# A change to a kernel

A Trainium2 kernel in raw Bass. Each change is traced through the code before it is run; then its result is given, and at the end why.

## The inputs

From the reference program:

~~~python
kernel_name = 'mk_seq_preln_d2_jaxref_r4_515e0a'
~~~

The reference program's inputs, by name, type and shape:

~~~text
L0_attn_x: float32 [4, 1024, 256]
L0_attn_W_in: float32 [256, 1024]
L0_attn_W_A: float32 [512, 16]
L0_attn_W_B: float32 [512, 16]
L0_attn_W_C: float32 [512, 16]
L0_attn_W_out: float32 [512, 256]
L0_attn_norm_w: float32 [512]
L0_ffn_gate_w: float32 [8, 256]
L0_ffn_gate_b: float32 [8]
L0_ffn_w1: float32 [8, 256, 512]
L0_ffn_b1: float32 [8, 512]
L0_ffn_w2: float32 [8, 512, 256]
L0_ffn_b2: float32 [8, 256]
L1_attn_W_qkv: float32 [768, 256]
L1_attn_W_o: float32 [256, 256]
L1_ffn_Wr: float32 [256, 16]
L1_ffn_Wg: float32 [16, 256, 128]
L1_ffn_Wu: float32 [16, 256, 128]
L1_ffn_Wd: float32 [16, 128, 256]
L1_ffn_Sg: float32 [256, 256]
L1_ffn_Su: float32 [256, 256]
L1_ffn_Sd: float32 [256, 256]
~~~

## The kernel

This version passes the check below. Parts that the changes do not touch are left out, as marked.

~~~python
import concourse.bass as bass
from concourse import mybir
from contextlib import ExitStack
FP32 = mybir.dt.float32
FP32R = mybir.dt.float32r
BF16 = mybir.dt.bfloat16
U32 = mybir.dt.uint32
ALU = mybir.AluOpType
ACT = mybir.ActivationFunctionType
AXX = mybir.AxisListType.X
P = 128
H = P // 2
BATCH, SEQ, DM = 4, 1024, 256
TOK = BATCH * SEQ
NT = TOK // P
TPB = SEQ // P
# ... lines 17 to 112 left out
def front(nc, sb, pb, sem, c, x_in, w_in_dram, w_abc_dram, w_out_dram, norm_w_dram, x1_dram, w_gate_dram, gate_b_dram,
          gathered, kept, E, fetch):
    ident, mhalf, one, neg_one, causal4 = c["ident"], c["mhalf"], c["one"], c["neg_one"], c["causal4"]
    B4, C = BATCH, TPB
# ... lines 117 to 236 left out
    def of_chunk(tile, ch):
        return tile[:].rearrange("p (b k) i -> p b k i", k=C)[:, :, ch, :]
    def live(ch):
        return 0 <= ch < C
    with nc.Block(no_gpsimd_drain=True) as block:
        @block.sync
        def _(sp):
# ... lines 244 to 262 left out
            for ch in range(C):
                store(ch)
                if ch + 3 < C:
# ... lines 266 to 273 left out
            for s in range(2):
                sp.wait_ge(x1_stored[s], 16 * (C // 2))
            sp.wait_ge(padded, 32 * E)
        @block.gpsimd
        def _(pool):
# ... lines 279 to 316 left out
            for k in range(C + 3):
# ... lines 318 to 345 left out
            for s in range(2):
                pool.wait_ge(scattered[s], 32 * B4 * (C // 2))
        @block.vector
        def _(dve):
# ... lines 350 to 415 left out
                nc.vector.scalar_tensor_tensor(out=state[:], in0=state[:], scalar=decay[:, q % 2:q % 2 + 1],
                                               in1=ps_s[:].rearrange("p b t -> p (b t)"), op0=ALU.mult,
                                               op1=ALU.add).then_inc(state_ready, 1)
            def measure_x1(q, b):
                n = B4 * q + b
                r_norm_chain.at(n)
                dve.wait_ge(x1_ready, n + 1)
                r_norm_chain.link(nc.vector.bn_stats(r_stats[:, b, :], x1[:, q % 2, b, :]))
                r_norm_chain.step(nc.vector.bn_aggr(r_mean_var[:, b, :], r_stats[:, b, :]))
            def spread_x1(r):
                r_norm_chain.wait()
                nc.vector.tensor_scalar(r_var_eps[:], r_mean_var[:, :, 1], LN_EPS, None, ALU.add).then_inc(r_var_ready, 1)
            def normalise_x1(r, b):
                if b == 0:
                    dve.wait_ge(r_rstd_ready, r + 1)
                    wait(dve, scattered[r % 2], 32 * B4 * (r // 2))
                nc.vector.tensor_scalar(r_xn[:, r % 2, b, :], x1[:, r % 2, b, :], r_mean_var[:, b, 0:1],
                                        r_rstd[:, b:b + 1], ALU.subtract, ALU.mult).then_inc(r_xn_ready, 1)
            def sort(r):
                sort_chain.at(r)
                dve.wait_ge(logits_done, r + 1)
                nc.vector.tensor_tensor(logits[:], ps_logits, gate_b[:].unsqueeze(1).broadcast_to([P, B4, E]),
                                        ALU.add).then_inc(logits_taken, 1)
                dve.wait_ge(logits_taken, r + 1)
                for b in range(B4):
                    sort_chain.step(nc.vector.max(best[:, b, :], logits[:, b, :]))
                sort_chain.wait()
                wait(dve, exp_ready, r)
                nc.vector.tensor_tensor(shifted[:], best[:], best[:, :, 0:1].broadcast_to([P, B4, E]),
                                        ALU.subtract).then_inc(shifted_ready, 1)
            def choose(r):
                top_chain.at(r)
                for b in range(B4):
                    top_chain.step(nc.vector.max_index(best_at[:, b, :], best[:, b, :], logits[:, b, :]))
                top_chain.wait()
                top_chain.link(nc.vector.tensor_copy(best_f[:], best_at[:, :, 0:2]))
                nc.vector.tensor_copy(of_chunk(best_all, r), best_f[:]).then_inc(kept_ready, 1)
                top_chain.link(nc.vector.tensor_tensor(hot[:].rearrange("p b i e -> p (b i) e"),
                                                       experts[:].unsqueeze(1).broadcast_to([P, 2 * B4, E]),
                                                       best_f[:].rearrange("p b i -> p (b i)").unsqueeze(2).broadcast_to([P, 2 * B4, E]),
                                                       ALU.is_equal))
                wait(dve, rank_done, r)
                nc.vector.tensor_tensor(both[:, 0:B4], hot[:, :, 0, :], hot[:, :, 1, :], ALU.add).then_inc(both_ready, 1)
            def weights(r):
                soft_chain.at(r)
                dve.wait_ge(exp_ready, r + 1)
                soft_chain.link(nc.vector.reduce_sum(total[:], expd[:], AXX))
                soft_chain.link(nc.vector.reciprocal(inv[:], total[:]))
                nc.vector.tensor_tensor(of_chunk(prob_all, r), expd[:, :, 0:2], inv[:].unsqueeze(2).broadcast_to([P, B4, 2]),
                                        ALU.mult).then_inc(kept_ready, 1)
            def place(u):
                place_chain.at(u)
                dve.wait_ge(rank_done, u + 1)
                wait(dve, row_ready, 2 * u)
                nc.vector.tensor_tensor(row[:], free_row[:].unsqueeze(1).broadcast_to([P, B4, E]),
                                        ps_rank[:, 0:B4 * E].rearrange("p (b e) -> p b e", e=E), ALU.add).then_inc(row_ready, 1)
                dve.wait_ge(row_ready, 2 * u + 1)
                nc.vector.tensor_tensor(free_row[:], free_row[:], ps_rank[:, B4 * E:(B4 + 1) * E], ALU.add).then_inc(row_ready, 1)
                place_chain.link(nc.vector.tensor_tensor(hot_row[:], hot[:], row[:].unsqueeze(2).broadcast_to([P, B4, 2, E]), ALU.mult))
                place_chain.link(nc.vector.reduce_sum(pos_f[:], hot_row[:], AXX))
                wait(dve, scattered[u % 2], 32 * B4 * (u // 2))
                nc.vector.tensor_copy(pos[:, u % 2], pos_f[:]).then_inc(pos_ready, 1)
                nc.vector.tensor_copy(of_chunk(pos_f_all, u), pos_f[:]).then_inc(kept_ready, 1)
            measure_x(0)
            for b in range(B4):
                normalise_x(0, b)
            dve.wait_ge(w_out_loaded, 32)
            for j in range(KI):
                nc.vector.tensor_scalar(w_out[:, j, :], w_out[:, j, :], norm_w[:, j:j + 1], None, ALU.mult).then_inc(w_steps, 1)
            dve.wait_ge(c["ready"], 6)
            dve.wait_ge(zeroed, 8)
            dve.wait_ge(set_up, 10)
            dve.wait_ge(w_gate_loaded, 32)
            for k in range(C + 3):
                q, r, u = k - 1, k - 2, k - 3
                if live(q):
                    operands(q)
                if live(q - 1) and live(q):
                    update_state(q - 1)
                if live(r):
# ... lines 496 to 502 stand in the diff
                if live(q):
                    keep_scores(q)
                if live(r):
                    for b in range(B4):
# ... lines 507 to 513 stand in the diff
                if live(k + 1):
                    measure_x(k + 1)
                if live(q):
                    sum_squares(q, 1)
                if live(k + 1):
                    normalise_x(k + 1, 0)
                if live(q):
                    mean_square(q, 0)
                if live(k + 1):
                    normalise_x(k + 1, 1)
                if live(k):
                    gate(k, 3)
                if live(q):
                    add(q, 0)
# ... lines 528 to 534 stand in the diff
                    sum_squares(q, 2)
# ... lines 536 to 554 stand in the diff
            nc.vector.tensor_copy(pad_row[:], free_row[0:1, :]).then_inc(list_ready, 1)
            chain.link(nc.vector.tensor_tensor(count[:], free_row[:], region[:], ALU.subtract))
            chain.link(nc.vector.tensor_scalar(count_i[:], count[:], float(P - 1), None, ALU.add))
            chain.link(nc.vector.tensor_scalar(count_i[:], count_i[:], P.bit_length() - 1, None, ALU.logical_shift_right))
            chain.link(nc.vector.tensor_copy(n_tiles[:], count_i[:]))
            chain.step(nc.vector.tensor_scalar(room[:], n_tiles[:], -float(P), float(CAP), ALU.mult, ALU.add))
            chain.link(nc.vector.tensor_tensor_scan(end[:], one_e[:], n_tiles[:], 0.0, ALU.mult, ALU.add))
            chain.link(nc.vector.tensor_scalar(passed[:, 0], end[:], place_no[:], None, ALU.is_le))
            chain.link(nc.vector.tensor_tensor(passed[:, 1], passed[:, 0], room[:], ALU.mult))
            chain.link(nc.vector.reduce_sum(sums_of[:], passed[:], AXX))
            nc.vector.tensor_scalar(entry[:, 0:1], sums_of[:, 0:1], float(E - 1), None, ALU.min).then_inc(entry_ready, 1)
            nc.vector.scalar_tensor_tensor(out=entry[:, 1:2], in0=place_no[:], scalar=float(P), in1=sums_of[:, 1:2], op0=ALU.mult,
                                           op1=ALU.add).then_inc(entry_ready, 1)
            chain.link(nc.vector.tensor_tensor(moved[:], end[:], n_tiles[:], ALU.subtract))
            chain.link(nc.vector.scalar_tensor_tensor(out=moved[:], in0=moved[:], scalar=float(P), in1=region[:], op0=ALU.mult, op1=ALU.subtract))
            dve.wait_ge(list_done, 1)
            nc.vector.tensor_copy(tile_list[:], ps_list[0:1, :, 0:n_list]).then_inc(list_ready, 1)
            dve.wait_ge(kept_ready, 3 * C)
            dve.wait_ge(list_ready, 2)
        @block.scalar
        def _(act):
            def copy_x(k, b):
                n = B4 * k + b
                act.wait_ge(tx_done, n + 1)
                wait(act, xz_done, 2 * (n - 1))
                nc.scalar.activation(xnt[:, n % 2], ps_ta[:, 0:KD, :], ACT.Copy).then_inc(xnt_ready, 1)
            def gate_a(k, b):
                n = B4 * k + b
                act.wait_ge(xz_done, 2 * n + 1)
                wait(act, gated_ready, n - 1)
                nc.scalar.activation(sig_a[:, n % 2, :], ps_h[0][:], ACT.Sigmoid).then_inc(sig_ready, 1)
            def gate_z(k, b):
                n = B4 * k + b
                act.wait_ge(xz_done, 2 * n + 2)
                wait(act, xi_ready, n - 1)
                nc.scalar.activation(sig_z[:, n % 2, :], ps_h[1][:], ACT.Sigmoid).then_inc(sig_ready, 1)
            def copy_xi(k, b):
                n = B4 * k + b
                act.wait_ge(xit_done, n + 1)
                wait(act, abc_done, n - 1)
                nc.scalar.activation(xit[:, n % 2], ps_ta[:], ACT.Copy).then_inc(xit_ready, 1)
            def copy_abc(k, b):
                n = B4 * k + b
                act.wait_ge(abc_done, n + 1)
                wait(act, bx_ready, 5 * (k - 1))
                nc.scalar.activation(abc[:, k % 2, b, :], ps_abc, ACT.Copy).then_inc(abc_ready, 1)
            def exp_a(q):
                act.wait_ge(clipped, q + 1)
                wait(act, cum_done, q)
                nc.scalar.activation(ea[:, :, 0:NS], a_clip[:], ACT.Exp).then_inc(ea_ready, 1)
            def soften(u):
                act.wait_ge(shifted_ready, u + 1)
                wait(act, kept_ready, 3 * u)
                nc.scalar.activation(expd[:], shifted[:], ACT.Exp).then_inc(exp_ready, 1)
            def exp_sums(q):
                act.wait_ge(cum_done, q + 1)
                wait(act, bx_ready, 5 * q)
                wait(act, state_ready, q - 1)
                nc.scalar.activation(e_inv[:].rearrange("p b n -> p (b n)"), ps_cum[:, 0:S4], ACT.Exp,
                                     scale=-1.0).then_inc(exps_ready, 1)
                nc.scalar.activation(e_all[:].rearrange("p i b n -> p (i b n)"), ps_cum[:, S4:5 * S4],
                                     ACT.Exp).then_inc(exps_ready, 1)
                nc.scalar.activation(decay[:, q % 2:q % 2 + 1], ps_cum[:, 5 * S4:5 * S4 + 1], ACT.Exp).then_inc(exps_ready, 1)
            def copy_bxt(q):
                act.wait_ge(bxt_done, q + 1)
                wait(act, s_done, q)
                nc.scalar.activation(bxt[:], ps_tb[:, 0, :], ACT.Copy).then_inc(bxt_ready, 1)
            def copy_c0(q):
                act.wait_ge(c0_done, q + 1)
                nc.scalar.activation(c0t[:], ps_tb[:], ACT.Copy).then_inc(c0_ready, 1)
            def copy_c1(q):
                act.wait_ge(c1_done, q + 1)
                nc.scalar.activation(c1t[:], ps_tb[:, :, H:P], ACT.Copy).then_inc(c1_ready, 1)
            def copy_cp(q):
                act.wait_ge(cp_done, q + 1)
                wait(act, y_done, B4 * q)
                nc.scalar.activation(cpt[:], ps_tb[:], ACT.Copy).then_inc(cp_ready, 1)
            def take(q, b):
                n = B4 * q + b
                act.wait_ge(y_done, n + 1)
# ... lines 635 to 644 left out
            for k in range(C + 3):
# ... lines 646 to 704 left out
        def _(pe):
# ... lines 706 to 823 left out
            def weigh(r, half):
                if half == 0:
                    pe.wait_ge(r_xnt_ready, 2 * r + 2)
                    if live(r + 2):
                        pe.wait_ge(abc_ready, B4 * (r + 2) + 2)
                    elif r + 2 == C:
                        pe.wait_ge(exps_ready, 3 * C)
                    else:
                        pe.wait_ge(logits_taken, r)
                elif live(r + 2):
                    pe.wait_ge(abc_ready, B4 * (r + 3))
                else:
                    wait(pe, row_ready, 2 * r)
                for b in range(half * 2, half * 2 + 2):
                    for kd in range(KD):
                        last = nc.tensor.matmul(ps_logits[:, b, :], r_xnt[:, kd, b, :], w_gate[:, kd, :],
                                                start=(kd == 0), stop=(kd == KD - 1))
                if half == 1:
                    last.then_inc(logits_done, 1)
            def rank(u):
                pe.wait_ge(both_ready, u + 1)
                if live(u + 3):
                    pe.wait_ge(abc_ready, B4 * (u + 3) + 2)
                elif u + 3 > C:
                    pe.wait_ge(logits_taken, u + 1)
                tiles = both[:].rearrange("p b e -> p (b e)")
                nc.tensor.matmul(ps_rank, earlier[:], tiles, start=True, stop=False)
                for j in range(1, B4 + 1):
                    last = nc.tensor.matmul(ps_rank[:, j * E:], all_ones[:], tiles[:, 0:(B4 + 1 - j) * E], start=False, stop=(j == B4))
                last.then_inc(rank_done, 1)
            pe.wait_ge(c["ready"], 6)
            turn_x(0, 0)
            pe.wait_ge(w_in_loaded, 16)
            for k in range(C + 3):
                q, r, u = k - 1, k - 2, k - 3
                if live(k):
                    go_in(k, 0, 0)
                if live(q):
                    turn_bx(q)
                if live(k):
                    turn_x(k, 1)
                    go_in(k, 0, 1)
                if live(q):
                    turn_c0(q)
                if live(k):
                    go_in(k, 1, 0)
                if live(q):
                    turn_c1(q)
                if live(k):
                    go_in(k, 1, 1)
                    turn_xi(k, 0)
                if live(q):
                    score(q)
                    turn_cp(q)
                if live(k):
                    turn_x(k, 2)
                    if k == 0:
                        pe.wait_ge(w_abc_loaded, 16)
                    states(k, 0)
                    go_in(k, 2, 0)
                if live(q):
                    if q == 0:
                        pe.wait_ge(w_steps, KI)
                    scan(q, 0)
                if live(k):
                    turn_xi(k, 1)
                    go_in(k, 2, 1)
                    turn_x(k, 3)
                if live(r):
                    turn_x1(r, 0)
                if live(q):
                    scan(q, 1)
                if live(k):
                    states(k, 1)
                if live(q):
                    go_out(q, 0)
                if live(r):
                    turn_x1(r, 1)
                if live(k):
                    go_in(k, 3, 0)
                    turn_xi(k, 2)
# ... lines 905 to 912 stand in the diff
                    states(k, 2)
                if live(q):
                    go_out(q, 1)
                if live(k):
                    turn_xi(k, 3)
                if live(q):
                    scan(q, 3)
                if live(k):
# ... lines 921 to 928 stand in the diff
                    cumulate(k)
                if live(q):
                    go_out(q, 3)
                if live(q + 1) and live(q):
                    new_state(q)
            pe.wait_ge(entry_ready, 2)
            for i in range(2):
                last = nc.tensor.matmul(ps_list[0:1, i, :], entry[:, i:i + 1], ident[:], start=True, stop=True)
            last.then_inc(list_done, 1)
RING = 6
def run_experts(nc, sb, pb, sem, c, name, E, gathered, outputs, kept, up, down, weights, late, by_row=False):
    ident = c["ident"]
    n_list = 2 * NT + E - 1
    width, w_up, b_up = up
    blocks, w_down, b_down = down
    hidden = blocks * P
    relu = b_up is not None
    tiles = kept["tiles"]
    x_t = sb(name + "x_t", [P, RING, gathered.shape[1]])
    xt = sb(name + "xt", [P, 2, KD, P])
    h = sb(name + "h", [P, 2, hidden])
    ht = sb(name + "ht", [P, 2, blocks, P])
    y = sb(name + "y", [P, RING, DM])
    if by_row:
        place, spare = sb(name + "place", [P, n_list], U32), sb(name + "spare", [P, n_list])
        place_taken, spare_ready = sem(name + "place_taken"), sem(name + "spare_ready")
    if not relu:
        sig = sb(name + "sig", [P, 2, hidden])
        act_g = sb(name + "act_g", [P, 2, hidden])
    ps_x = pb(name + "ps_x", [P, KD, P])
    ps_h = [pb(f"{name}ps_h{s}", [P, width]) for s in range(2)]
    ps_ht = [pb(f"{name}ps_ht{s}", [P, blocks, P]) for s in range(2)]
    ps_y = [pb(f"{name}ps_y{s}", [P, DM]) for s in range(2)]
    x_loaded = [sem(f"{name}x_loaded{s}") for s in range(RING)]
    stored = [sem(f"{name}stored{s}") for s in range(RING)]
    xt_done, xt_ready, h_done, sig_ready, gated, h_ready, ht_done, ht_ready, y_done, y_ready = (sem(name + n) for n in (
        "xt_done", "xt_ready", "h_done", "sig_ready", "gated", "h_ready", "ht_done", "ht_ready", "y_done", "y_ready"))
    def entries(eng, t, what, top):
        n = min(4, n_list - t)
        return nc.values_load_multi_w_load_instructions(
            tiles[0:1, what, t:t + n], engines=[eng.engine], min_val=0, max_val=top,
            skip_runtime_bounds_check_because="every entry of the list is a minimum with this bound, or made from one")[1]
    def live(t):
        return 0 <= t < n_list
    with nc.Block(no_gpsimd_drain=True) as block:
        @block.sync
        def _(sp):
            row = {}
            def load(t):
                if t % 4 == 0:
                    row.update(enumerate(entries(sp, t, 1, E * CAP + (E - 1) * P), t))
                wait(sp, xt_done, t - RING + 1)
                if by_row:
                    wait(sp, place_taken, t - RING + 1)
                sp.dma_start(x_t[:, t % RING, :], gathered[bass.ds(row[t], P), :]).then_inc(x_loaded[t % RING], 16)
            for t in range(n_list):
                load(t)
        if by_row:
            @block.gpsimd
            def _(pool):
                def send(t):
                    pool.wait_ge(place_taken, t + 1)
                    pool.wait_ge(y_ready, t + 1)
                    nc.gpsimd.indirect_dma_start(out=outputs[:, :], out_offset=bass.IndirectOffsetOnAxis(ap=place[:, t:t + 1], axis=0),
                                                 in_=y[:, t % RING, :], in_offset=None).then_inc(stored[t % RING], 16)
                nc.gpsimd.iota(spare[:], pattern=[[P, n_list]], base=2 * TOK, channel_multiplier=1,
                               allow_small_or_imprecise_dtypes=True).then_inc(spare_ready, 1)
                for t in range(n_list):
                    send(t)
                for s in range(RING):
                    pool.wait_ge(stored[s], 16 * len(range(s, n_list, RING)))
        @block.tensor
        def _(pe):
            expert = {}
            def look_up(t):
                expert.update(enumerate(entries(pe, t, 0, E - 1), t))
            def turn_x(t):
                pe.wait_ge(x_loaded[t % RING], 16 * (t // RING) + 16)
                wait(pe, xt_ready, t)
                for j in range(KD):
# ... lines 1009 to 1031 left out
            pe.wait_ge(*weights)
# ... lines 1033 to 1044 left out
        def _(dve):
# ... lines 1046 to 1065 left out
            def take_place(t):
                dve.wait_ge(x_loaded[t % RING], 16 * (t // RING) + 16)
                nc.vector.tensor_tensor(place[:, t:t + 1], x_t[:, t % RING, DM:DM + 1], spare[:, t:t + 1], ALU.min).then_inc(place_taken, 1)
            dve.wait_ge(*weights)
# ... lines 1070 to 1109 left out
def run_wide_experts(nc, sb, pb, sem, c, E, gathered, outputs, kept, w1_dram, b1_turned, w_down, b_down, weights, late):
# ... lines 1111 to 1135 left out
    def live(t):
        return 0 <= t < n_list
    with nc.Block(no_gpsimd_drain=True) as block:
# ... lines 1139 to 1155 left out
        def _(pe):
# ... lines 1157 to 1182 left out
            pe.wait_ge(*weights)
# ... lines 1184 to 1193 left out
        def _(dve):
# ... lines 1195 to 1206 left out
            dve.wait_ge(*weights)
# ... lines 1208 to 1284 left out
    def live(g):
        return 0 <= g < groups
# ... lines 1287 to 1517 left out
def attention(nc, sb, pb, sem, c, q_first, k_first, first_loaded, qkt_dram, v_dram, heads_dram, inv_dram, fetch):
# ... lines 1519 to 1555 left out
    chunks, place, diagonals = [], {}, []
    for n, together in enumerate(order):
        pieces, col = [], 0
        for kc, h in together:
            q0, width = region[kc, h]
            pieces.append((kc, q0, col, width))
            place[kc, h] = (n, n * STC + col, q0)
# ... lines 1563 to 1605 left out
    def live(p):
        return 0 <= p < pairs
    with nc.Block(no_gpsimd_drain=True) as block:
# ... lines 1609 to 1741 left out
        def _(pe):
# ... lines 1743 to 1773 left out
            def average(p, r):
# ... lines 1775 to 1778 left out
                pe.wait_ge(exp_ready, NX * p + max(NST * head + place[kc, q0 // STC][0] + 1 for head, kc, q0, *_ in steps))
# ... lines 1780 to 1782 left out
                for g, (head, kc, q0, width, col) in enumerate(steps):
                    _, at, first = place[kc, q0 // STC]
# ... lines 1785 to 1817 left out
def back(nc, sb, pb, sem, c, E, heads_dram, inv_dram, res_dram, gathered, w_o_dram, w_gate_dram, total, xnt,
# ... lines 1819 to 1888 left out
    def live(g):
        return 0 <= g < NG
# ... lines 1891 to 1896 left out
    with nc.Block(no_gpsimd_drain=True) as block:
# ... lines 1898 to 1968 left out
        def _(dve):
# ... lines 1970 to 1997 left out
            def choose(g):
                tiles = range(g * G, (g + 1) * G)
                these = slice(g * G, (g + 1) * G)
                dve.wait_ge(logits_done, g + 1)
                nc.vector.tensor_copy(logits[:, these, :], ps_logits[g % 2]).then_inc(logits_taken, 1)
                top_chain.at(g)
                dve.wait_ge(logits_taken, g + 1)
                for t in tiles:
                    top_chain.step(nc.vector.max(best[:, t, :], logits[:, t, :]))
                top_chain.wait()
                for j, t in enumerate(tiles):
                    top_chain.step(nc.vector.max_index(best_at[:, j, :], best[:, t, :], logits[:, t, :]))
                top_chain.wait()
                top_chain.link(nc.vector.tensor_copy(best_all[:, these, :], best_at[:, :, 0:2]))
                top_chain.link(nc.vector.tensor_tensor(hot[:].rearrange("p j i e -> p (j i) e"),
                                                       experts[:].unsqueeze(1).broadcast_to([P, 2 * G, E]),
                                                       best_all[:, these, :].rearrange("p j i -> p (j i)").unsqueeze(2).broadcast_to([P, 2 * G, E]),
                                                       ALU.is_equal))
                wait(dve, rank_done, g)
                nc.vector.tensor_tensor(both[:, 0:G], hot[:, :, 0, :], hot[:, :, 1, :], ALU.add).then_inc(both_ready, 1)
# ... lines 2018 to 2029 left out
            def place(g):
                place_chain.at(g)
                dve.wait_ge(rank_done, g + 1)
                wait(dve, row_ready, 2 * g)
                nc.vector.tensor_tensor(row[:], free_row[:].unsqueeze(1).broadcast_to([P, G, E]),
                                        ps_rank[:, 0:G * E].rearrange("p (j e) -> p j e", e=E), ALU.add).then_inc(row_ready, 1)
                dve.wait_ge(row_ready, 2 * g + 1)
                nc.vector.tensor_tensor(free_row[:], free_row[:], ps_rank[:, G * E:(G + 1) * E], ALU.add).then_inc(row_ready, 1)
                place_chain.link(nc.vector.tensor_tensor(hot_row[:], hot[:], row[:].unsqueeze(2).broadcast_to([P, G, 2, E]), ALU.mult))
                place_chain.link(nc.vector.reduce_sum(pos_f_all[:, g * G:(g + 1) * G, :], hot_row[:], AXX))
                nc.vector.tensor_copy(pos[:, g * G:(g + 1) * G, :], pos_f_all[:, g * G:(g + 1) * G, :]).then_inc(pos_ready, 1)
# ... lines 2041 to 2043 left out
            for tick in range(NG + 3):
# ... lines 2045 to 2049 left out
                if live(tick - 3):
                    place(tick - 3)
                if adding(tick) is not None:
                    add_shared(adding(tick))
                if live(tick - 2):
                    choose(tick - 2)
# ... lines 2056 to 2117 left out
        def _(pe):
# ... lines 2119 to 2133 left out
            def weigh(g):
                pe.wait_ge(xt_ready, g + 1)
                wait(pe, logits_taken, g - 1)
                for j in range(G):
                    for kd in range(KD):
                        last = nc.tensor.matmul(ps_logits[g % 2][:, j, :], xnt[:, kd, (g * G + j) * P:(g * G + j + 1) * P], w_gate[:, kd, :],
                                                start=(kd == 0), stop=(kd == KD - 1))
                last.then_inc(logits_done, 1)
            def rank(g):
                pe.wait_ge(both_ready, g + 1)
                tiles = both[:].rearrange("p j e -> p (j e)")
                nc.tensor.matmul(ps_rank, earlier[:], tiles, start=True, stop=False)
                for j in range(1, G + 1):
                    last = nc.tensor.matmul(ps_rank[:, j * E:], all_ones[:], tiles[:, 0:(G + 1 - j) * E], start=False, stop=(j == G))
                last.then_inc(rank_done, 1)
# ... lines 2149 to 2170 left out
            for tick in range(NG + 3):
# ... lines 2172 to 2175 left out
                if live(tick - 3):
                    rank(tick - 3)
                if going_up(tick) is not None:
                    go_up(going_up(tick))
                if live(tick - 1):
                    if tick == 1:
                        pe.wait_ge(w_loaded, 16)
                    weigh(tick - 1)
# ... lines 2184 to 2189 left out
def finish(nc, sb, pb, sem, c, outputs, kept, total, xnt, weights, out_dram):
    w_up, w_down, w_loaded = weights
# ... lines 2192 to 2211 left out
    def live(k):
        return 0 <= k < NS
# ... lines 2214 to 2306 left out
def build(nc, x, w_in, w_abc, w_out, norm_w, gate_w, gate_b, w1, b1, w2, b2, w_qkv, w_o, rope, w_route, w_gu, w_d,
# ... lines 2308 to 2335 left out
    with ExitStack() as whole:
# ... lines 2337 to 2341 left out
        with ExitStack() as first:
# ... lines 2343 to 2346 left out
            with ExitStack() as weights:
                wsb = lambda n, s, d=FP32: weights.enter_context(nc.sbuf_tensor(n, s, d))
# ... lines 2349 to 2416 left out
def load_shared(eng, weights, sg, su, sd):
    w_up, w_down, loaded = weights
# ... lines 2419 to 2461 left out
~~~

## The check

Each version is built for the chip and then run in the instruction-level simulator with its race detector on. The run must end, and the outputs must be finite and agree with the reference within bounds. A version can fail by a data race, a semaphore race, a deadlock, NaN or inf, wrong values, a read of memory that it has not written, or a refusal by the build. The simulator fills memory that was never written with NaN and refuses most reads of bytes that still belong to an earlier tile. The race detector takes semaphore waits and drains, with what follows from them, as order. Queue order serves between TensorE's matmuls and transposes, except in the row-tile case below; on another engine it does not order a compute instruction's write after an earlier compute instruction's read, whatever the distance. It also counts as data races, when nothing orders them, two engines on one PSUM bank and 32-partition quadrant, reads included; two matmuls from different row tiles of one tiling mode into one bank and quadrant; and two Pool instructions in which different Q7 cores both read or both write the same 16 partitions, the cores being counted from each operand's start partition. A wait on an engine's compute instruction covers its earlier compute instructions. Most reads of SBUF or PSUM bytes last written under another tensor's name are refused, padding included.

## Change 1, to the kernel above

~~~diff
--- before.py
+++ after.py
@@ -496,7 +496,7 @@
                     spread_x1(r)
                 if live(k):
                     gate(k, 0)
-                if live(u):
+                if live(u) and u < C - 2:
                     choose(u)
                 if live(k):
                     gate(k, 1)
@@ -507,7 +507,7 @@
                         normalise_x1(r, b)
                 if live(k):
                     gate(k, 2)
-                if live(u):
+                if live(u) and u < C - 2:
                     weights(u)
                 if live(q):
                     sum_squares(q, 0)
@@ -528,7 +528,7 @@
                 if live(k + 1):
                     normalise_x(k + 1, 2)
                     normalise_x(k + 1, 3)
-                if live(u):
+                if live(u) and u < C - 2:
                     place(u)
                 if live(q):
                     measure_x1(q, 0)
@@ -536,19 +536,27 @@
                     mean_square(q, 1)
                     add(q, 1)
                     measure_x1(q, 1)
+                if k >= C and live(r):
+                    sort(r)
+                    choose(r)
                 if live(k):
                     clip(k)
                 if live(q):
                     sum_squares(q, 3)
                     mean_square(q, 2)
-                if live(r):
+                if live(r) and k < C:
                     sort(r)
                 if live(q):
                     add(q, 2)
                     mean_square(q, 3)
                     measure_x1(q, 2)
+                if k >= C and live(r):
+                    place(r)
+                if live(q):
                     add(q, 3)
                     measure_x1(q, 3)
+                if k >= C and live(r):
+                    weights(r)
             chain = Chain(dve, list_steps, 11)
             chain.at(0)
             dve.wait_ge(row_ready, 2 * C)
@@ -905,8 +913,10 @@
                     go_in(k, 3, 1)
                 if live(r):
                     weigh(r, 0)
-                if live(u):
+                if live(u) and u < C - 2:
                     rank(u)
+                if live(r) and k >= C:
+                    weigh(r, 1)
                 if live(q):
                     scan(q, 2)
                 if live(k):
@@ -921,8 +931,10 @@
                     states(k, 3)
                 if live(q):
                     go_out(q, 2)
-                if live(r):
+                if live(r) and k < C:
                     weigh(r, 1)
+                if live(r) and k >= C:
+                    rank(r)
                 if live(k + 1):
                     turn_x(k + 1, 0)
                 if live(k):
~~~

### Trace

1. The hunks, in diff order.
- DVE: `choose(u)`, `weights(u)` and `place(u)` are limited to u < C - 2. They touch `best`, `hot`, `both`, `expd`, `pos`, `row` and `kept_ready`.
- DVE: for k >= C, `sort(r)` and `choose(r)` move in after `measure_x1(q, 1)`, `place(r)` after `measure_x1(q, 2)`, and `weights(r)` to the end of the tick. The old `sort(r)` runs only for k < C.
- PE: `rank(u)` is limited to u < C - 2. For k >= C, `weigh(r, 1)` comes before `scan(q, 2)`.
- PE: the old `weigh(r, 1)` runs only for k < C. For k >= C, `rank(r)` comes after `go_out(q, 2)`. Both touch `ps_logits` and `ps_rank`.

2. Coverage. C = 1024/128 = 8 and k runs 0..10. The old pipeline covers u = 0..5, at k = 3..8. The new path covers r = 6 at k = 8 and r = 7 at k = 9. At k = 10 r is 8 and u is 7, so neither path runs. Every chunk gets each of sort, choose, weights and place once. `weigh` and `rank` also run once per chunk, so `row_ready` reaches 16 and `kept_ready` 24, which are the final waits.

3. First trip of the new order, k = 8, on PE: weigh(6,0), rank(5), weigh(6,1), scan(7,2), ..., go_out(7,2), rank(6), go_out(7,3). weigh(6,0) waits for `exps_ready` 24. rank(5) waits for `both_ready` 6, and `choose(5)` gives that early in DVE tick 8. weigh(6,1) takes `wait(pe, row_ready, 2 * r)`, which is 12, given by place(5). Does place(5) need a PE instruction queued behind weigh(6,1)? Before it DVE runs sum_squares(7,0) and (7,1), mean_square(7,0) and add(7,0). By their indices these use scans 0 and 1 and go_out(7,0), all queued earlier. sum_squares(7,2) comes after place(5). No cycle appears.

4. sort(6) waits for `logits_done` 7, from weigh(6,1). Before it DVE has sum_squares(7,2) and add(7,1), which use scan(7,2) and go_out(7,1); PE reaches both before rank(6). rank(6) then waits for `both_ready` 7 and, as u + 3 = 9 > C, `logits_taken` 7. Both come from sort(6) and choose(6), which precede add(7,2). place(6) follows add(7,2), which needs go_out(7,2), queued before rank(6). add(7,3) follows place(6), and go_out(7,3) follows rank(6). The two queues advance together.

5. PSUM. The waits suggest that `ps_logits` and `ps_rank` share a bank; the allocation is left out. The Trainium skill's PSUM page says that two engines on one bank and quadrant collide even on disjoint columns. rank(5) to place(5) to weigh(6,1) is held by `row_ready` 12. sort(6) to rank(6) is held by `logits_taken` 7. What holds weigh(7,0) behind place(6), which now reads `ps_rank` before it? Its printed waits are `r_xnt_ready` 16 and `logits_taken` 7, and neither names place(6).

6. Following `r_xnt_ready` 16: it marks the transposed form of `r_xn` for chunk 7. That comes from `normalise_x1(7, b)`, whose `r_xn_ready` increments occur in DVE tick 9, after place(6) in tick 8. A wait on a DVE instruction covers earlier ones, so the path DVE, turn_x1(7), ACT copy, weigh(7,0) covers place(6)'s reads. The bodies of turn_x1 and the copy are left out, but this data path needs those waits. weigh(7,1) also waits for `row_ready` 14, and rank(7) for `logits_taken` 8.

7. Does rank(5)'s `start=True` between the halves of weigh(6) spoil logits? The PSUM page says that `first_mm` clears bits, not data. Each `ps_logits[:, b, :]` group is complete after its kd loop, and the second half starts its own groups. The rank accumulation has nothing between its matmuls. Values survive.

8. sort(6) may now read `ps_logits` while PE runs scan(7,3) and go_out(7,2). Could those write its bank? place(5) already reads `ps_rank` against the same scan window in the passing order. If the two tiles share a bank, as the waits indicate, the exposure is the same; states and cumulate need live(k), which is false at 8.

9. DVE hazards with sort and choose adjacent. `best` for chunk 6 is written by max steps, and `sort_chain.wait()` follows them. `logits` is written before the `logits_taken` wait. Rewriting `best_f` in choose(6) follows the linked `hot` operation of choose(5), which covers the earlier kept copy. `hot` was last read by the linked `hot_row` of place(5). `both` waits for `rank_done` 6, and in choose(7) for 7, from rank(6) in PE tick 8. `pos_f` is rewritten after the `hot_row` link of the same place, whose completion covers the preceding copies.

10. `expd` and `kept_ready`. For chunks 6 and 7 the increment order becomes choose, place, weights. soften(7) waits for 21. The increments of chunks 0..6 make 21, and the last is now weights(6), the reader of `expd`. soften(6) waits for 18, reached by place(5) in tick 8. sort(7) waits for `exp_ready` 7 before rewriting `shifted`. That ordering is sound.

11. weights(6) waits for `exp_ready` 7, and it now precedes spread_x1(7) and normalise_x1(7). If ACT queues soften(6) after the copy of chunk 7's `r_xnt`, there is a cycle. The ACT loop is left out. In the passing DVE order weights(u) precedes sum_squares(q, 0), while turn_x1(r, 0) follows scan(q, 0) on PE, so a soften ahead of the r copies is the natural placing. weights(6) being last in its tick fits that. soften(6) itself needs only `shifted_ready` 7 and `kept_ready` 18. No printed line makes a cycle.

12. Scatter slots. place(6) needs `scattered[0]` at 32·4·3 = 384, from chunks 0, 2 and 4; place(7) needs chunks 1, 3 and 5 on slot 1. Chunk 5's positions exist in tick 8, and the earlier places do not ask for their own scatter.

13. No printed hazard remains open. The riskiest new access is weigh(7,0) writing the bank that place(6) reads, closed by `r_xnt_ready` through normalise_x1(7). The residual risk is a deadlock through the hidden position of soften. The forecast is that the check is met.

Verdict before the run: it passes the check (chance of passing: 77 in 100).

### Result

The version passed the check. It also gave the right result on a Trainium2 chip.

## Why change 1 passed

A near version deadlocked:

~~~text
DeadlockException: Deadlock detected!
simulate(): machine quiescent with 42 timeline(s) still parked — deadlock:
  core 0 I-101: parked on SemWait { wait: SyncWait { sync_type: semaphore, id: 161, ant_name: Some("p_x1_ready"), wait_mode: sem_ge_imm, wait_value: Some(32), wait_reg: None }, receive_overhead_ns: 0 }
  core 0 I-1627: parked on SemWait { wait: SyncWait { sync_type: semaphore, id: 178, ant_name: Some("p_rank_done"), wait_mode: sem_ge_imm, wait_value: Some(6), wait_reg: None }, receive_overhead_ns: 11 }
[cut]
~~~

From that version to this one:

~~~diff
--- before.py
+++ after.py
@@ -914,8 +914,8 @@
                 if live(r):
                     weigh(r, 0)
+                if live(u) and u < C - 2:
+                    rank(u)
                 if live(r) and k >= C:
                     weigh(r, 1)
-                if live(u) and u < C - 2:
-                    rank(u)
                 if live(q):
                     scan(q, 2)
~~~

At tick 8 the tensor queue now holds `weigh(6, 0)`, `rank(5)`, `weigh(6, 1)`, `scan(7, 2)`. The fragile spot is the order of the second and third. `weigh(6, 1)` has r + 2 = 8, which is not live, so it takes `wait(pe, row_ready, 2 * r)`, that is 12. The twelfth increment comes from `place(5)`, which first takes `dve.wait_ge(rank_done, u + 1)`, that is 6. Only `rank(5)` gives that sixth increment.

With `rank(u)` placed ahead of `weigh(r, 1)`, `rank(5)` has only `both_ready` 6 to meet, from `choose(5)` earlier in the DVE tick, so the chain runs through.

The near version has those two calls the other way round. The wait for `row_ready` 12 then sits ahead of the only instruction that can lead to it. Its message fits: I-1627 is parked on `p_rank_done` at 6, the wait of `place(5)`. I-101, on `p_x1_ready` at 32, is likely a downstream victim. The cut message does not print the tensor engine's own parked wait.

The deciding rule comes from the code: an engine cannot reach an instruction queued behind its own unmet wait, and here that instruction starts the chain that meets it.

The trace in hindsight. Step 3 decided it: it asked whether `place(5)` needs a PE instruction queued behind `weigh(6,1)` and, with `rank(5)` ahead, found no cycle. The near version reverses just that pair. Recounted, 24, 12, 6, 16, 14, 21, 18 and 384 all hold.



Step 5 inferred a shared bank and step 6 assumed the bodies of `turn_x1` and its copy. Step 8 leaned on left-out allocation and on the earlier exposure. Step 11 guessed where ACT queues `soften(6)`. The pass settles step 11's deadlock doubt and, for the simulator's detector, the race doubts. Step 13 ranked `weigh(7,0)` riskiest, although the near version broke at the place step 3 had closed.

To carry over. When a software-pipelined kernel pulls a stage earlier on an in-order engine queue, trace each semaphore its wait needs back through the other engine to the producing call, and check that this call stands ahead of the wait on the same queue, especially in the drain ticks where the wait takes another branch.
